# A change to a kernel

A Trainium2 kernel in raw Bass. Each change is traced through the code before it is run; then its result is given, and at the end why.

## The inputs

From the reference program:

~~~python
kernel_name = 'mk_xattn_seq_d2_seqx_r8_2ecdf2'
~~~

The reference program's inputs, by name, type and shape:

~~~text
x: float32 [64, 128, 128]
ctx_1024: float32 [64, 77, 128]
mask_Bx1xSxS2_ff0: float32 [64, 1, 128, 77]
mask_1x1xSxS2_ff0: float32 [1, 1, 128, 77]
mask_1xSxS2_bk1: bool [1, 128, 77]
L0_xattn_ln1_w: float32 [128]
L0_xattn_ln2_w: float32 [128]
L0_xattn_Wq: float32 [128, 1024]
L0_xattn_Wk: float32 [128, 256]
L0_xattn_Wv: float32 [128, 256]
L0_xattn_Wo: float32 [1024, 128]
L0_xattn_Wgate: float32 [128, 512]
L0_xattn_Wup: float32 [128, 512]
L0_xattn_Wdown: float32 [512, 128]
L1_xattn_position_encoding: float32 [1, 512, 128]
L1_xattn_content_bias: float32 [16, 64]
L1_xattn_position_bias: float32 [16, 64]
L1_xattn_segment_encoding: float32 [2, 16, 64]
L1_xattn_segment_bias: float32 [16, 64]
L1_xattn_Wq: float32 [128, 16, 64]
L1_xattn_Wk: float32 [128, 16, 64]
L1_xattn_Wv: float32 [128, 16, 64]
L1_xattn_Wr: float32 [128, 16, 64]
L1_xattn_Wo: float32 [128, 16, 64]
L1_xattn_ln1_gamma: float32 [128]
L1_xattn_ln1_beta: float32 [128]
L1_xattn_W1: float32 [128, 512]
L1_xattn_b1: float32 [512]
L1_xattn_W2: float32 [512, 128]
L1_xattn_b2: float32 [128]
L1_xattn_ln2_gamma: float32 [128]
L1_xattn_ln2_beta: float32 [128]
~~~

## The kernel

This version passes the check below. Parts that the changes do not touch are left out, as marked.

~~~python
from contextlib import ExitStack
import concourse.bass as bass
from concourse import mybir
F32 = mybir.dt.float32
U8 = mybir.dt.uint8
ALU = mybir.AluOpType
ACT = mybir.ActivationFunctionType
AX = mybir.AxisListType
B, S, C, H = 64, 128, 77, 128
NH, D = 16, 64
CC = NH // 2
GKV = 4
FF = 512
FC = FF // 128
J = S + C - 1
CW1 = C + 1
VW = D + 1
BANKS = [(0, 6), (6, 11), (11, 16)]
Z_HEADS = [(0, 3), (3, 6), (6, 9), (9, 12), (12, 15), (15, 16)]
BANK = 512
S_BANKS = (0, 1, 6, 7)
SCALE = 1.0 / 8.0
EPS0, EPS1 = 1e-6, 1e-12
def at_least(eng, sem, value):
    if isinstance(value, int) and value <= 0:
        return
    eng.wait_ge(sem, value)
def upto_last(count):
    return min(count, B) if isinstance(count, int) else count
def dma_after(sp, sem, value):
    if isinstance(value, int):
        at_least(sp, sem, value)
    else:
        sp.wait_ge(sem, value)
        sp.nop(nofuse=True)
def by_pairs(eng, first, end, step):
    with eng.Fori(first // 2, end // 2) as half:
        for k in range(2):
            step(2 * half + (first % 2 + k), (first + k) % 2)
def bcast_mid(ap, n):
    return ap.unsqueeze(1).to_broadcast([ap.shape[0], n, ap.shape[1]])
def bcast_last(ap, n):
    return ap.unsqueeze(2).to_broadcast([ap.shape[0], ap.shape[1], n])
def layer0(nc, d, x1T, ident, ps, halfneg):
    with ExitStack() as ctx:
        def sb(name, shape, dt=F32):
            return ctx.enter_context(nc.sbuf_tensor("l0_" + name, shape, dt))
        def sem(name):
            return ctx.enter_context(nc.semaphore("l0_" + name))
# ... lines 50 to 57 left out
        XC = [sb(f"XC{p}", [128, 2, H]) for p in range(2)]
        XT = [sb(f"XT{p}", [128, S]) for p in range(2)]
        CT = [sb(f"CT{p}", [128, C]) for p in range(2)]
        MK = [sb(f"MK{p}", [128, C]) for p in range(2)]
        XR = [sb(f"XR{p}", [128, H]) for p in range(2)]
# ... lines 63 to 67 left out
        KS = sb("KS", [C, GKV * D])
        KA = sb("KA", [C, GKV * D])
        KB = sb("KB", [C, GKV * D])
        VA = [sb(f"VA{p}", [C, GKV, VW]) for p in range(2)]
        QA = sb("QA", [128, NH, D])
        QB = sb("QB", [128, NH, D])
        QT = sb("QT", [128, CC, S])
        KT = sb("KT", [128, 2, C])
        P = sb("P", [128, NH, C])
        MX = sb("MX", [128, NH])
        PT = sb("PT", [C, NH, S])
        RS = sb("RS", [128, NH])
        A = sb("A", [128, NH * D])
        AT = sb("AT", [128, CC, S])
        XP = sb("XP", [128, H])
# ... lines 83 to 86 left out
        HN = sb("HN", [128, H])
        HNT = sb("HNT", [128, S])
        TH = sb("TH", [128, FF])
        SG = sb("SG", [128, FF])
        HT = sb("HT", [128, FC, S])
# ... lines 92 to 109 left out
        NW = 8
# ... lines 111 to 113 left out
            def load(b, p):
                dma_after(sp, rope_s_ready, b - 1)
                dma_after(sp, q_ready, b - 1)
                dma_after(sp, kv_ready, b - 1)
                dma_after(sp, s_masked, 2 * (b - 1))
                sp.dma_start(XC[p][:, 0, :], d["x"][b, :, :]).then_inc(x_in[p], 16)
                sp.dma_start(XC[p][0:C, 1, :], d["ctx"][b, :, :]).then_inc(x_in[p], 16)
                sp.dma_start(XT[p][:, :], d["xT"][b, :, :]).then_inc(x_in[p], 16)
                sp.dma_start(CT[p][:, :], d["ctxT"][:, b, :]).then_inc(x_in[p], 16)
                sp.dma_start(MK[p][:, :], d["mask"][b, :, :]).then_inc(x_in[p], 16)
            def load_residual(b, p):
                dma_after(sp, xp_ready, b - 1)
                sp.dma_start(XR[p][:, :], d["x"][b, :, :]).then_inc(xr_in[p], 16)
# ... lines 127 to 137 left out
            def both(b, p):
                load(b, p)
                load_residual(b, p)
            by_pairs(sp, 2, B, both)
        @block.tensor
        def _(pe):
            def project(f, p):
                at_least(pe, x_in[p], 40 * (f - p) + 80)
                at_least(pe, s_masked, 2 * f)
                for k in range(2):
                    mm = nc.tensor.matmul(ps[:, k, :], XT[p][:, :], wq[:, k * 512:(k + 1) * 512], start=True, stop=True)
                mm.then_inc(q_ready, 1)
            def project_kv(f, p):
                at_least(pe, xp_ready, f - 1)
                nc.tensor.matmul(ps[0:C, 2, :], CT[p][:, :], wkv[:, :], start=True, stop=True).then_inc(kv_ready, 1)
            def transpose_probs(m):
                at_least(pe, at_out, 2 * m)
                at_least(pe, a_ready, 3 * m)
                at_least(pe, s_masked, 2 * (m + 1))
                pe.wait_ge(p_ready, 2 * (m + 1))
                for g, bank in enumerate((3, 4, 5, 7)):
                    for n in range(4 * g, 4 * g + 4):
                        mm = nc.tensor.transpose(ps[0:C, bank, (n % 4) * S:(n % 4 + 1) * S], P[:, n, :], ident[:, :])
                    mm.then_inc(pt_ready, 1)
            def transpose_normed(e):
                pe.wait_ge(hn_ready, e + 1)
                nc.tensor.transpose(ps[:, 6, 0:S], HN[:, :], ident[:, :]).then_inc(hnt_ready, 1)
            def gate_up(e):
                pe.wait_ge(hnt_out, e + 1)
                for k in range(FC):
                    mm = nc.tensor.matmul(ps[:, 6, k * S:(k + 1) * S], wgu[:, k * 128:(k + 1) * 128], HNT[:, :],
                                          start=True, stop=True)
                mm.then_inc(gate_ready, 1)
                at_least(pe, pt_out_v, upto_last(e + 2))
                for k in range(FC):
                    mm = nc.tensor.matmul(ps[:, 7, k * S:(k + 1) * S], wgu[:, FF + k * 128:FF + (k + 1) * 128], HNT[:, :],
                                          start=True, stop=True)
                mm.then_inc(up_ready, 1)
            def weigh_values(m, p):
                pe.wait_ge(pt_out, 3 * (m + 1))
                pe.wait_ge(pt_out_v, m + 1)
                for k, (a, z) in enumerate(BANKS):
                    for n in range(a, z):
                        g = n // 4
                        mm = nc.tensor.matmul(ps[:, 3 + k, (n - a) * VW:(n - a + 1) * VW], PT[:, n, :], VA[p][:, g, :],
                                              start=True, stop=True)
                mm.then_inc(pv_ready, 1)
            def transpose_k(f):
                pe.wait_ge(kv_out, f + 1)
                pe.wait_ge(k_roped, f + 1)
                for a in range(2):
                    mm = nc.tensor.transpose(ps[:, 2, a * C:(a + 1) * C], KA[:, a * 128:(a + 1) * 128], ident[0:C, 0:C])
                mm.then_inc(kt_ready, 1)
            def transpose_q(f, k):
                if k == 0:
                    at_least(pe, silu_ready, f - 1)
                    if isinstance(f, int) and f < 2:
                        at_least(pe, s_masked, 2 * f)
                        at_least(pe, pt_out_v, f)
                    pe.wait_ge(q_roped, f + 1)
                else:
                    at_least(pe, ht_ready, f - 1)
                for c in range(4 * k, 4 * k + 4):
# ... lines 201 to 214 left out
            def transpose_attn(m):
                pe.wait_ge(a_ready, 3 * (m + 1))
                for k in range(2):
                    for c in range(4 * k, 4 * k + 4):
                        mm = nc.tensor.transpose(ps[:, 3 + k, (c % 4) * S:(c % 4 + 1) * S],
                                                 A[:, c * 128:(c + 1) * 128], ident[:, :])
                    mm.then_inc(at_ready, 1)
            def down(e):
                pe.wait_ge(ht_ready, e + 1)
                at_least(pe, q_parts, upto_last(e + 3))
                at_least(pe, s_masked, 2 * upto_last(e + 2))
                for k in range(FC):
                    nc.tensor.matmul(ps[:, 0, 0:S], wd[:, k, :], HT[:, k, :], start=(k == 0), stop=False)
                nc.tensor.matmul(ps[:, 0, 0:S], XP[:, :], ident[:, :], start=False, stop=True).then_inc(down_ready, 1)
            def project_out(m):
                pe.wait_ge(at_out, 2 * (m + 1))
                for c in range(CC):
                    mm = nc.tensor.matmul(ps[:, 2, 0:H], AT[:, c, :], wo[:, c, :], start=(c == 0), stop=(c == CC - 1))
                mm.then_inc(wo_ready, 1)
            def step(t, p, front=True, mid=True, end=True):
                if front:
                    project(t + 1, 1 - p)
                    project_kv(t + 1, 1 - p)
                if end:
                    transpose_normed(t - 1)
                if mid:
                    transpose_probs(t)
                if end:
                    gate_up(t - 1)
                if mid:
                    weigh_values(t, p)
                if front:
                    transpose_k(t + 1)
                    transpose_q(t + 1, 0)
                if end:
                    down(t - 1)
                if front:
                    transpose_q(t + 1, 1)
                    scores(t + 1)
                if mid:
                    transpose_attn(t)
                if mid:
                    project_out(t)
# ... lines 258 to 268 left out
            def kv_evict(f, p):
                act.wait_ge(rstd_ready, f + 1)
                act.wait_ge(kv_ready, f + 1)
                at_least(act, k_parts, f)
                at_least(act, pv_ready, f - 1)
                nc.scalar.activation(KS[:, :], ps[0:C, 2, 0:GKV * D], ACT.Copy, scale=rstd[p][0:C, 1:2])
                nc.scalar.activation(VA[p][:, :, 0:D], ps[0:C, 2, GKV * D:].rearrange("c (g d) -> c g d", g=GKV),
                                     ACT.Copy, scale=rstd[p][0:C, 1:2]).then_inc(kv_out, 1)
            def probs_evict(m):
                for g, bank in enumerate((3, 4, 5)):
                    act.wait_ge(pt_ready, 4 * m + g + 1)
                    if g == 0:
                        at_least(act, pv_ready, m)
                    nc.scalar.copy(PT[:, 4 * g:4 * g + 4, :], ps[0:C, bank, :].rearrange("c (n q) -> c n q", n=4)).then_inc(pt_out, 1)
            def normed_evict(e):
                act.wait_ge(hnt_ready, e + 1)
                at_least(act, up_ready, e)
                nc.scalar.copy(HNT[:, :], ps[:, 6, 0:S]).then_inc(hnt_out, 1)
            def tanh(e):
                act.wait_ge(gate_ready, e + 1)
                at_least(act, silu_ready, e)
                nc.scalar.activation(TH[:, :], ps[:, 6, :], ACT.Tanh, scale=0.5).then_inc(tanh_ready, 1)
            def k_evict(f):
                at_least(act, s_ready, 2 * f)
                act.wait_ge(kt_ready, f + 1)
                nc.scalar.copy(KT[:, :, :], ps[:, 2, 0:2 * C].rearrange("p (a c) -> p a c", a=2)).then_inc(kt_out, 1)
            def q_evict(f, k):
                act.wait_ge(qt_ready, 2 * f + k + 1)
                nc.scalar.copy(QT[:, 4 * k:4 * k + 4, :], ps[:, 6 + k, :].rearrange("c (n q) -> c n q", n=4)).then_inc(qt_out, 1)
            def exps(f):
                for k in range(2):
                    act.wait_ge(s_centred, 2 * f + k + 1)
                    nc.scalar.activation(P[:, 8 * k:8 * k + 8, :], P[:, 8 * k:8 * k + 8, :], ACT.Exp).then_inc(p_ready, 1)
            def attn_evict(m):
                at_least(act, wo_ready, m)
                for k in range(2):
                    act.wait_ge(at_ready, 2 * m + k + 1)
                    nc.scalar.copy(AT[:, 4 * k:4 * k + 4, :], ps[:, 3 + k, :].rearrange("c (n q) -> c n q", n=4)).then_inc(at_out, 1)
            def x1_evict(e):
                act.wait_ge(down_ready, e + 1)
                nc.scalar.copy(x1T[:, e, :], ps[:, 0, 0:S]).then_inc(x1t_out, 1)
            def step(t, p, front=True, mid=True, end=True):
                if front:
                    kv_evict(t + 1, 1 - p)
                if end:
                    normed_evict(t - 1)
                if mid:
                    probs_evict(t)
                if end:
                    tanh(t - 1)
                if front:
                    k_evict(t + 1)
                    q_evict(t + 1, 0)
                if end:
                    x1_evict(t - 1)
                if front:
                    q_evict(t + 1, 1)
                if mid:
                    attn_evict(t)
                if front:
                    exps(t + 1)
# ... lines 330 to 339 left out
            def mean_squares(f, p):
                at_least(dve, x_in[p], 40 * (f - p) + 80)
                at_least(dve, summed, f)
                nc.vector.tensor_tensor(sq[:, :, :], XC[p][:, :, :], XC[p][:, :, :], ALU.mult).then_inc(squared, 1)
                dve.wait_ge(squared, f + 1)
                nc.vector.tensor_reduce(ss[:, :], sq[:, :, :], AX.X, ALU.add).then_inc(summed, 1)
                dve.wait_ge(summed, f + 1)
                at_least(dve, rstd_ready, f)
                nc.vector.tensor_scalar(ms[:, :], ss[:, :], 1.0 / H, EPS0, ALU.mult, ALU.add).then_inc(mean_ready, 1)
            def scaled_rope(f, p):
                dve.wait_ge(rstd_ready, f + 1)
                at_least(dve, q_parts, f)
                nc.vector.tensor_scalar(rope_s[:, :], rope_q[:, :], rstd[p][:, 0:1], None, ALU.mult).then_inc(rope_s_ready, 1)
            def rope(f):
                dve.wait_ge(q_ready, f + 1)
                dve.wait_ge(rope_s_ready, f + 1)
                at_least(dve, qt_ready, 2 * f)
                at_least(dve, q_roped, f)
                q = ps[:, 0:2, :].rearrange("p k (n d) -> p (k n) d", d=D)
                nc.vector.tensor_tensor(QA[:, :, :], q, bcast_mid(rope_s[:, 0:D], NH), ALU.mult)
                nc.vector.tensor_tensor(QB[:, :, 0:D // 2], q[:, :, D // 2:], bcast_mid(rope_s[:, D:D + D // 2], NH), ALU.mult)
                nc.vector.tensor_tensor(QB[:, :, D // 2:], q[:, :, 0:D // 2], bcast_mid(rope_s[:, D + D // 2:], NH),
                                        ALU.mult).then_inc(q_parts, 1)
            def probs_evict(m):
                dve.wait_ge(pt_ready, 4 * (m + 1))
                at_least(dve, pv_ready, m)
                nc.vector.tensor_copy(PT[:, 12:16, :], ps[0:C, 7, :].rearrange("c (n q) -> c n q", n=4)).then_inc(pt_out_v, 1)
            def silu(e):
                dve.wait_ge(tanh_ready, e + 1)
                at_least(dve, ht_ready, e)
                nc.vector.scalar_tensor_tensor(SG[:, :], TH[:, :], 1.0, ps[:, 6, :], ALU.add, ALU.mult).then_inc(silu_ready, 1)
                dve.wait_ge(silu_ready, e + 1)
                dve.wait_ge(up_ready, e + 1)
                at_least(dve, down_ready, e)
                nc.vector.tensor_tensor(HT[:, :, :].rearrange("p k q -> p (k q)"), SG[:, :], ps[:, 7, :], ALU.mult).then_inc(ht_ready, 1)
            def normalise(m):
                dve.wait_ge(pv_ready, m + 1)
                at_least(dve, a_ready, 3 * m)
                for k, (a, z) in enumerate(BANKS):
                    o = ps[:, 3 + k, 0:(z - a) * VW].rearrange("p (n d) -> p n d", d=VW)
                    nc.vector.reciprocal(RS[:, a:z].unsqueeze(2), o[:, :, D:VW]).then_inc(sum_inv, 1)
                at_least(dve, at_ready, 2 * m)
                for k, (a, z) in enumerate(BANKS):
                    o = ps[:, 3 + k, 0:(z - a) * VW].rearrange("p (n d) -> p n d", d=VW)
                    dve.wait_ge(sum_inv, 3 * m + k + 1)
                    nc.vector.tensor_tensor(A[:, a * D:z * D].rearrange("p (n d) -> p n d", d=D), o[:, :, 0:D],
                                            bcast_last(RS[:, a:z], D), ALU.mult).then_inc(a_ready, 1)
# ... lines 387 to 413 left out
            def step(t, p, front=True, mid=True, end=True, more=True):
                if front:
                    rope(t + 1)
                if mid:
                    probs_evict(t)
                if end:
                    silu(t - 1)
                if mid:
                    normalise(t)
                if front:
                    mask_max(t + 1, 1 - p)
                    if more:
                        mean_squares(t + 2, p)
                if mid:
                    residual_norm(t, p)
                if front and more:
                    scaled_rope(t + 2, p)
# ... lines 431 to 456 left out
            def rstd_x(f, p):
                pool.wait_ge(mean_ready, f + 1)
                at_least(pool, kv_out, f - 1)
                nc.gpsimd.tensor_tensor(rstd[p][:, :], ms[:, :], halfneg[:, 0:2], ALU.pow).then_inc(rstd_ready, 1)
            def rope_sum(f):
                pool.wait_ge(q_parts, f + 1)
                nc.gpsimd.tensor_tensor(QA[:, :, :], QA[:, :, :], QB[:, :, :], ALU.add).then_inc(q_roped, 1)
# ... lines 464 to 476 left out
            def centre(f):
                for k in range(2):
                    pool.wait_ge(s_max, 2 * f + k + 1)
                    nc.gpsimd.tensor_tensor(P[:, 8 * k:8 * k + 8, :], P[:, 8 * k:8 * k + 8, :],
                                            bcast_last(MX[:, 8 * k:8 * k + 8], C), ALU.subtract).then_inc(s_centred, 1)
            def rstd_mlp(m):
                pool.wait_ge(mean2_ready, m + 1)
                at_least(pool, hn_ready, m)
                nc.gpsimd.tensor_tensor(rs2[:, :], ms2[:, :], halfneg[:, 0:1], ALU.pow).then_inc(rstd2_ready, 1)
            def step(t, p, front=True, mid=True, more=True):
                if front:
                    rope_keys(t + 1)
                    rope_sum(t + 1)
                    centre(t + 1)
                    if more:
                        rstd_x(t + 2, p)
                if mid:
                    rstd_mlp(t)
# ... lines 495 to 504 left out
def prepare1(nc, d, t, ident, ones, ps):
    MT, GM, WT, U, DW, DC, ctxT = t["MT"], t["GM"], t["WT"], t["U"], t["DW"], t["DC"], t["ctxT"]
    with ExitStack() as ctx:
        def sb(name, shape, dt=F32):
            return ctx.enter_context(nc.sbuf_tensor("pr_" + name, shape, dt))
        def sem(name):
            return ctx.enter_context(nc.semaphore("pr_" + name))
# ... lines 512 to 527 left out
        def _(sp):
            sp.dma_start(wr[:, :], d["wr1"]).then_inc(w_in, 16)
            sp.dma_start(pos[:, :], d["pos"]).then_inc(w_in, 16)
            sp.dma_start(small[:, :, :], d["small"]).then_inc(w_in, 16)
            sp.dma_start(wqT[:, :, :], d["wqT"]).then_inc(w_in, 16)
            sp.dma_start(wkT[:, :, :], d["wkT"]).then_inc(w_in, 16)
            sp.dma_start(ctxT[:, :, :], d["ctxT"]).then_inc(w_in, 16)
        @block.tensor
        def _(pe):
# ... lines 537 to 541 left out
            for n in range(NH):
                if s < 8:
                    pe.wait_ge(rs_out, s + 1)
                    pe.wait_ge(r_out, s + 1)
                else:
                    pe.wait_ge(step_out, s - 7)
                o = 64 * (n % 2)
# ... lines 549 to 598 left out
        def _(dve):
# ... lines 600 to 602 left out
            dve.wait_ge(small_out, 1)
            nc.vector.tensor_tensor(pr[:, 0, :], sbias, se0, ALU.mult)
            nc.vector.tensor_tensor(pr[:, 1, :], sbias, dse[:, :], ALU.mult).then_inc(small_out, 1)
            for c in range(CC):
                dve.wait_ge(r_ready, c + 1)
                nc.vector.tensor_scalar(rS[:, c, :], ps[:, c, 0:J], se0[:, c:c + 1], None, ALU.add).then_inc(rs_out, 1)
                nc.vector.tensor_copy(rT[:, c, :], ps[:, c, 0:J]).then_inc(r_out, 1)
            for c in range(CC):
                dve.wait_ge(r_out, c + 1)
                nc.vector.tensor_scalar(rT[:, c, :], rT[:, c, :], pb[:, c:c + 1], None, ALU.mult).then_inc(r_out, 1)
            s = 0
            for table in (GM, WT):
                for n in range(NH):
                    dve.wait_ge(step_ready, s + 1)
                    nc.vector.tensor_scalar(table[:, n, :], ps[:, s % 8, 0:J], SCALE, None, ALU.mult).then_inc(step_out, 1)
                    s += 1
            for g in range(4):
                dve.wait_ge(step_ready, s + 1)
                first = 8 * (g // 2) + g % 2
                nc.vector.tensor_scalar(MT[:, first:first + 7:2, :], ps[:, s % 8, :].rearrange("p (n h) -> p n h", n=4), SCALE, None,
                                        ALU.mult).then_inc(step_out, 1)
                s += 1
            for table in (cw, DW):
                for u in range(2):
                    dve.wait_ge(step_ready, s + 1)
                    nc.vector.tensor_scalar(table[:, u:NH:2], ps[:, s % 8, 0:CC], SCALE, None, ALU.mult).then_inc(step_out, 1)
                    s += 1
            for u in range(2):
                dve.wait_ge(step_ready, s + 1)
                nc.vector.tensor_scalar(bc[:, u:NH:2], ps[:, s % 8, 0:CC], SCALE, None, ALU.mult)
                nc.vector.tensor_scalar(DC[:, u:NH:2], ps[:, s % 8, CC:2 * CC], SCALE, None, ALU.mult).then_inc(step_out, 1)
                s += 1
            dve.wait_ge(step_out, s)
            nc.vector.tensor_tensor(WT[:, :, :], WT[:, :, :], bcast_last(bc[:, :], J), ALU.add).then_inc(consts, 1)
            dve.wait_ge(u_ready, 1)
            dve.wait_ge(dse_out, 1)
            for lo, hi, first, last in ((64, 128, 0, C), (0, 64, 1, CW1)):
                for k in range(3):
                    a, z = max(first, 26 * k), min(last, 26 * k + 26)
                    nc.vector.tensor_copy(U[lo:hi, :, a:z], ps[lo:hi, k, (a - 26 * k) * NH:(z - 26 * k) * NH]
                                          .rearrange("p (c n) -> p n c", n=NH)).then_inc(u_out, 1)
def position_terms(nc, t, bd, x1T, ps):
    GM, WT, U = t["GM"], t["WT"], t["U"]
    with ExitStack() as ctx:
        def sb(name, shape, dt=F32):
            return ctx.enter_context(nc.sbuf_tensor("pt_" + name, shape, dt))
        def sem(name):
            return ctx.enter_context(nc.semaphore("pt_" + name))
        xq = [sb(f"xq{p}", [128, 2, B]) for p in range(2)]
        ev = [sb(f"ev{p}", [128, NH, CW1]) for p in range(2)]
        xq_ready, g_ready, w_added, u_added = sem("xq_ready"), sem("g_ready"), sem("w_added"), sem("u_added")
        stored = [sem(f"stored{p}") for p in range(2)]
        block = ctx.enter_context(nc.Block())
        def loop(eng, step):
            step(0, 0)
            step(1, 1)
            by_pairs(eng, 2, S // 2, step)
        @block.scalar
        def _(act):
            def step(k, p):
                at_least(act, g_ready, 3 * (k - 1))
                nc.scalar.copy(xq[p][:, :, :], x1T[:, :, bass.ds(2 * k, 2)].rearrange("p b s -> p s b")).then_inc(xq_ready, 1)
            loop(act, step)
        @block.tensor
        def _(pe):
            def step(k, p):
                pe.wait_ge(xq_ready, k + 1)
                at_least(pe, w_added, 3 * (k - 1))
                for g, (a, z) in enumerate(BANKS):
                    nc.tensor.matmul(ps[:, 3 * p + g, 0:(z - a) * CW1], xq[p][:, :, :].rearrange("p s b -> p (s b)"),
                                     GM[:, a:z, bass.ds(S - 2 - 2 * k, CW1)], start=True, stop=True).then_inc(g_ready, 1)
            loop(pe, step)
        @block.vector
        def _(dve):
            def step(k, p):
                at_least(dve, stored[p], 16 * (k - p))
                for g, (a, z) in enumerate(BANKS):
                    dve.wait_ge(g_ready, 3 * k + g + 1)
                    nc.vector.tensor_tensor(ev[p][:, a:z, :], ps[:, 3 * p + g, 0:(z - a) * CW1].rearrange("p (n c) -> p n c", c=CW1),
                                            WT[:, a:z, bass.ds(S - 2 - 2 * k, CW1)], ALU.add).then_inc(w_added, 1)
            loop(dve, step)
        @block.gpsimd
        def _(pool):
            def step(k, p):
                pool.wait_ge(w_added, 3 * k + 3)
                nc.gpsimd.tensor_tensor(ev[p][:, :, :], ev[p][:, :, :], U[:, :, :], ALU.add).then_inc(u_added, 1)
            loop(pool, step)
        @block.sync
        def _(sp):
            def step(k, p):
                dma_after(sp, u_added, k + 1)
                for s in range(2):
                    sp.dma_start(bd[:, 2 * k + s, :], ev[p][64 * s:64 * s + 64, :, :].rearrange("b n c -> b (n c)")).then_inc(stored[p], 16)
            loop(sp, step)
            for p in range(2):
                sp.wait_ge(stored[p], 32 * (S // 4))
def layer1(nc, d, t, bd, out, x1T, ident, ps, halfneg):
    MT, DW, DC, ctxT = t["MT"], t["DW"], t["DC"], t["ctxT"]
    with ExitStack() as ctx:
        def sb(name, shape, dt=F32):
            return ctx.enter_context(nc.sbuf_tensor("l1_" + name, shape, dt))
        def sem(name):
            return ctx.enter_context(nc.semaphore("l1_" + name))
        wv = sb("wv", [128, NH * D])
        wo = sb("wo", [128, CC, H])
        w1 = sb("w1", [128, FF])
        w2 = sb("w2", [128, FC, H])
        b1 = sb("b1", [128, FC])
        rows = sb("rows", [128, 5, H])
        seg8 = sb("seg8", [128, C], U8)
        seg = sb("seg", [128, C])
        nm = sb("nm", [128, C])
        XT = [sb(f"XT{p}", [128, S]) for p in range(2)]
        CT = [sb(f"CT{p}", [128, C]) for p in range(2)]
        BD = [sb(f"BD{p}", [128, NH, CW1]) for p in range(2)]
        DS = sb("DS", [128, NH])
        T = sb("T", [128, NH, C])
        Z = sb("Z", [128, NH, 2, C])
        X1 = [sb(f"X1{p}", [128, H]) for p in range(2)]
        VA = [sb(f"VA{p}", [C, NH, VW]) for p in range(2)]
        P = sb("P", [128, NH, C])
        MX = sb("MX", [128, NH])
        PT = sb("PT", [C, NH, S])
        RS = sb("RS", [128, NH])
        A = sb("A", [128, NH * D])
        AT = sb("AT", [128, CC, S])
        Y = sb("Y", [128, 2, H])
        st = sb("st", [128, 2, 6])
        mv = sb("mv", [128, 2, 2])
        ve = sb("ve", [128, 2])
        rs = sb("rs", [128, 2])
        NRM = sb("NRM", [128, 2, H])
        Z1 = sb("Z1", [128, H])
        ZB = sb("ZB", [128, H])
        ZT = sb("ZT", [128, S])
        HT = sb("HT", [128, FC, S])
        OUT = [sb(f"OUT{p}", [128, H]) for p in range(2)]
        w_in, pads = sem("w_in"), sem("pads")
        bd_in = [sem(f"bd_in{p}") for p in range(2)]
        stored = [sem(f"stored{p}") for p in range(2)]
        names = ("seg_ready xt_ready dd_ready ds_ready t_seg t_mask t_ready z_ready z_out v_ready v_out s_ready s_added s_max "
                 "s_centred p_ready pt_ready pt_out pt_out_v pv_ready sum_inv a_ready at_ready at_out wo_ready "
                 "y_ready stat1 var1 rstd1 nrm1 z1_ready zb_ready zt_ready zt_out h_ready ht_out down_ready "
                 "w_ready stat2 var2 rstd2 nrm2 out_ready").split()
        e = {n: sem(n) for n in names}
        NW = 8
        block = ctx.enter_context(nc.Block())
        @block.sync
        def _(sp):
            def load(b, p):
                dma_after(sp, e["t_ready"], b - 1)
                v = bd[b, :, :].rearrange("(k s) e -> s k e", s=2)
                for s in range(2):
                    w = NH * CW1 - 1
                    sp.dma_start(BD[p][s:128:2, :, :].rearrange("q n c -> q (n c)")[:, 0:w], v[s, :, 1 - s:1 - s + w]).then_inc(bd_in[p], 16)
            load(0, 0)
            load(1, 1)
            for tile, n in ((wv, "wv1"), (w1, "w1"), (b1, "b1"), (seg8, "seg"), (nm, "cmask")):
                sp.dma_start(tile[:, :], d[n]).then_inc(w_in, 16)
            sp.dma_start(wo[:, :, :], d["wo1"]).then_inc(w_in, 16)
            sp.dma_start(w2[:, :, :], d["w2"]).then_inc(w_in, 16)
            sp.dma_start(rows[:, :, :], d["rows"].partition_broadcast(128)).then_inc(w_in, 16)
            def step(b, p):
                load(b, p)
                store(b - 2, p)
            def store(b, p):
                dma_after(sp, e["out_ready"], b + 1)
                sp.dma_start(out[b, :, :], OUT[p][:, :]).then_inc(stored[p], 16)
            by_pairs(sp, 2, B, step)
            store(B - 2, 0)
            store(B - 1, 1)
            for p in range(2):
                sp.wait_ge(stored[p], 16 * (B // 2))
        @block.tensor
        def _(pe):
            def rows_and_segments(f, p, rows_of=True, more=True):
                if rows_of:
                    at_least(pe, e["pt_out_v"], f)
                    at_least(pe, e["v_out"], 2 * f + 2)
                    mm = nc.tensor.transpose(ps[:, 7, 128:256], XT[p][:, :], ident[:, :])
                if more:
                    pe.wait_ge(e["xt_ready"], f + 2)
                    mm = nc.tensor.matmul(ps[:, 7, 0:NH], XT[1 - p][:, :], DW[:, :], start=True, stop=True)
                mm.then_inc(e["dd_ready"], 1)
            def fold_context(f, part):
                if part == 0:
                    at_least(pe, e["s_added"], 3 * f)
                for k in range(3):
                    if part == 1:
                        pe.wait_ge(e["z_out"], 3 * f + k + 1)
                    a, z = Z_HEADS[3 * part + k]
                    for n in range(a, z):
                        w = 2 * C
                        mm = nc.tensor.matmul(ps[:, k, (n - a) * w:(n - a + 1) * w], MT[:, n, :],
                                              ctxT[:, bass.ds(f, 2), :].rearrange("p b c -> p (b c)"), start=True, stop=True)
                    mm.then_inc(e["z_ready"], 1)
            def transpose_probs(m):
                at_least(pe, e["at_out"], 2 * m)
                at_least(pe, e["a_ready"], 3 * m)
                at_least(pe, e["w_ready"], m - 1)
                pe.wait_ge(e["v_out"], 2 * upto_last(m + 2))
                pe.wait_ge(e["p_ready"], 3 * (m + 1))
                for g, bank in enumerate((3, 4, 5, 7)):
                    for n in range(4 * g, 4 * g + 4):
                        mm = nc.tensor.transpose(ps[0:C, bank, (n % 4) * S:(n % 4 + 1) * S], P[:, n, :], ident[:, :])
                    mm.then_inc(e["pt_ready"], 1)
            def transpose_normed(b):
                pe.wait_ge(e["z1_ready"], b + 1)
                nc.tensor.transpose(ps[:, 6, 0:S], Z1[:, :], ident[:, :]).then_inc(e["zt_ready"], 1)
            def up(b):
                pe.wait_ge(e["zt_out"], b + 1)
                for k in range(FC):
                    mm = nc.tensor.matmul(ps[:, 6, k * S:(k + 1) * S], w1[:, k * 128:(k + 1) * 128], ZT[:, :], start=True, stop=True)
                mm.then_inc(e["h_ready"], 1)
            def weigh_values(m, p):
                pe.wait_ge(e["pt_out"], 3 * (m + 1))
                pe.wait_ge(e["pt_out_v"], m + 1)
                for k, (a, z) in enumerate(BANKS):
                    for n in range(a, z):
                        mm = nc.tensor.matmul(ps[:, 3 + k, (n - a) * VW:(n - a + 1) * VW], PT[:, n, :], VA[p][:, n, :],
                                              start=True, stop=True)
                mm.then_inc(e["pv_ready"], 1)
            def values(f, p):
                at_least(pe, e["w_ready"], f - 2)
                at_least(pe, e["a_ready"], 3 * (f - 1))
                pe.wait_ge(e["ds_ready"], f + 1)
                for k, bank in enumerate((5, 7)):
                    nc.tensor.matmul(ps[0:C, bank, :], CT[p][:, :], wv[:, k * 512:(k + 1) * 512], start=True, stop=True) \
                        .then_inc(e["v_ready"], 1)
            def scores(f, p):
                if p == 0:
                    pe.wait_ge(e["z_out"], 3 * f + 6)
                else:
                    pe.wait_ge(e["s_added"], 3 * f)
                for k, (a, z) in enumerate(BANKS):
                    nc.tensor.matmul(ps[:, k, 0:(z - a) * C], XT[p][:, :], Z[:, a:z, p, :],
                                     start=True, stop=True).then_inc(e["s_ready"], 1)
            def transpose_attn(m):
                pe.wait_ge(e["a_ready"], 3 * (m + 1))
                for k in range(2):
                    for c in range(4 * k, 4 * k + 4):
                        mm = nc.tensor.transpose(ps[:, 3 + k, (c % 4) * S:(c % 4 + 1) * S], A[:, c * 128:(c + 1) * 128], ident[:, :])
                    mm.then_inc(e["at_ready"], 1)
            def down(b):
                pe.wait_ge(e["ht_out"], b + 1)
                at_least(pe, e["w_ready"], b)
                for k in range(FC):
                    mm = nc.tensor.matmul(ps[:, 5, 0:H], HT[:, k, :], w2[:, k, :], start=(k == 0), stop=(k == FC - 1))
                mm.then_inc(e["down_ready"], 1)
            def project_out(m, p):
                pe.wait_ge(e["at_out"], 2 * (m + 1))
                for c in range(CC):
                    mm = nc.tensor.matmul(ps[:, 6, 0:H], AT[:, c, :], wo[:, c, :], start=(c == 0), stop=(c == CC - 1))
                mm.then_inc(e["wo_ready"], 1)
            def step(t, p, front=True, mid=True, end=True, more=True):
                if front:
                    values(t + 1, 1 - p)
                    if p == 1:
                        fold_context(t + 1, 0)
                if mid:
                    transpose_probs(t)
                if front and p == 1:
                    fold_context(t + 1, 1)
                if end:
                    transpose_normed(t - 1)
                    up(t - 1)
                if mid:
                    weigh_values(t, p)
                if front:
                    scores(t + 1, 1 - p)
                    rows_and_segments(t + 1, 1 - p, more=more)
                if mid:
                    transpose_attn(t)
                if end:
                    down(t - 1)
                if mid:
                    project_out(t, p)
            pe.wait_ge(w_in, 16 * NW)
            rows_and_segments(-1, 1, rows_of=False)
            step(-1, 1, mid=False, end=False)
            step(0, 0, end=False)
            step(1, 1)
            step(2, 0)
            by_pairs(pe, 3, B - 3, step)
            step(B - 3, 1)
            step(B - 2, 0, more=False)
            step(B - 1, 1, front=False)
            step(B, 0, front=False, mid=False)
        @block.scalar
        def _(act):
            def fetch(f, p):
                if not isinstance(f, int) or f >= 2:
                    act.wait_ge(e["dd_ready"], f)
                nc.scalar.copy(XT[p][:, :], x1T[:, f, :])
                nc.scalar.copy(CT[p][:, :], ctxT[:, f, :]).then_inc(e["xt_ready"], 1)
            def fold_evict(f, part):
                if part == 0:
                    at_least(act, e["s_ready"], 3 * f)
                for k in range(3 * part, 3 * part + 3):
                    a, z = Z_HEADS[k]
                    act.wait_ge(e["z_ready"], 3 * f + k + 1)
                    nc.scalar.copy(Z[:, a:z, :, :].rearrange("p n b c -> p (n b c)"), ps[:, k % 3, 0:(z - a) * 2 * C]) \
                        .then_inc(e["z_out"], 1)
            def probs_evict(m):
                for g, bank in enumerate((3, 4, 5)):
                    act.wait_ge(e["pt_ready"], 4 * m + g + 1)
                    if g == 0:
                        at_least(act, e["pv_ready"], m)
                    nc.scalar.copy(PT[:, 4 * g:4 * g + 4, :], ps[0:C, bank, :].rearrange("c (n q) -> c n q", n=4)).then_inc(e["pt_out"], 1)
            def normed_evict(b):
                act.wait_ge(e["zt_ready"], b + 1)
                at_least(act, e["h_ready"], b)
                nc.scalar.copy(ZT[:, :], ps[:, 6, 0:S]).then_inc(e["zt_out"], 1)
            def relu(b):
                act.wait_ge(e["h_ready"], b + 1)
                at_least(act, e["down_ready"], b)
                for k in range(FC):
                    last = nc.scalar.activation(HT[:, k, :], ps[:, 6, k * S:(k + 1) * S], ACT.Relu, bias=b1[:, k:k + 1])
                last.then_inc(e["ht_out"], 1)
            def values_evict(f, p):
                at_least(act, e["pv_ready"], f - 1)
                for k in range(2):
                    act.wait_ge(e["v_ready"], 2 * f + k + 1)
                    nc.scalar.copy(VA[p][:, 8 * k:8 * k + 8, 0:D], ps[0:C, 5 + 2 * k, :].rearrange("c (n d) -> c n d", d=D)).then_inc(e["v_out"], 1)
            def exps(f):
                for k, (a, z) in enumerate(BANKS):
                    act.wait_ge(e["s_centred"], 3 * f + k + 1)
                    nc.scalar.activation(P[:, a:z, :], P[:, a:z, :], ACT.Exp).then_inc(e["p_ready"], 1)
            def attn_evict(m):
                at_least(act, e["wo_ready"], m)
                for k in range(2):
                    act.wait_ge(e["at_ready"], 2 * m + k + 1)
                    nc.scalar.copy(AT[:, 4 * k:4 * k + 4, :], ps[:, 3 + k, :].rearrange("c (n q) -> c n q", n=4)).then_inc(e["at_out"], 1)
            def step(t, p, front=True, mid=True, end=True, more=True):
                if front and more:
                    fetch(t + 2, p)
                if front:
                    values_evict(t + 1, 1 - p)
                    if p == 1:
                        fold_evict(t + 1, 0)
                if mid:
                    probs_evict(t)
                if front and p == 1:
                    fold_evict(t + 1, 1)
                if end:
                    normed_evict(t - 1)
                    relu(t - 1)
                if mid:
                    attn_evict(t)
                if front:
                    exps(t + 1)
            act.wait_ge(pads, 1)
            act.wait_ge(w_in, 16 * NW)
            fetch(0, 0)
            step(-1, 1, mid=False, end=False)
            step(0, 0, end=False)
            step(1, 1)
            step(2, 0)
            by_pairs(act, 3, B - 3, step)
            step(B - 3, 1)
            step(B - 2, 0, more=False)
            step(B - 1, 1, front=False)
            step(B, 0, front=False, mid=False)
        @block.vector
        def _(dve):
            def rows_and_segments(f, p, rows_of=True, more=True):
                dve.wait_ge(e["dd_ready"], f + 2)
                if more:
                    at_least(dve, e["t_seg"], f + 1)
                    last = nc.vector.tensor_tensor(DS[:, :], ps[:, 7, 0:NH], DC[:, :], ALU.add)
                if rows_of:
                    at_least(dve, e["y_ready"], f - 1)
                    last = nc.vector.tensor_copy(X1[p][:, :], ps[:, 7, 128:256])
                last.then_inc(e["ds_ready"], 1)
            def probs_evict(m):
                dve.wait_ge(e["pt_ready"], 4 * (m + 1))
                at_least(dve, e["pv_ready"], m)
                nc.vector.tensor_copy(PT[:, 12:16, :], ps[0:C, 7, :].rearrange("c (n q) -> c n q", n=4)).then_inc(e["pt_out_v"], 1)
            def normalise(m):
                dve.wait_ge(e["pv_ready"], m + 1)
                at_least(dve, e["a_ready"], 3 * m)
                for k, (a, z) in enumerate(BANKS):
                    o = ps[:, 3 + k, 0:(z - a) * VW].rearrange("p (n d) -> p n d", d=VW)
                    nc.vector.reciprocal(RS[:, a:z].unsqueeze(2), o[:, :, D:VW]).then_inc(e["sum_inv"], 1)
                at_least(dve, e["at_ready"], 2 * m)
                for k, (a, z) in enumerate(BANKS):
                    o = ps[:, 3 + k, 0:(z - a) * VW].rearrange("p (n d) -> p n d", d=VW)
                    dve.wait_ge(e["sum_inv"], 3 * m + k + 1)
                    nc.vector.tensor_tensor(A[:, a * D:z * D].rearrange("p (n d) -> p n d", d=D), o[:, :, 0:D],
                                            bcast_last(RS[:, a:z], D), ALU.mult).then_inc(e["a_ready"], 1)
            def add_max(f):
                at_least(dve, e["pt_ready"], 4 * f)
                at_least(dve, e["s_centred"], 3 * f)
                dve.wait_ge(e["t_ready"], f + 1)
                for k, (a, z) in enumerate(BANKS):
                    dve.wait_ge(e["s_ready"], 3 * f + k + 1)
                    nc.vector.tensor_tensor(P[:, a:z, :], ps[:, k, 0:(z - a) * C].rearrange("p (n c) -> p n c", c=C),
                                            T[:, a:z, :], ALU.add).then_inc(e["s_added"], 1)
                for k, (a, z) in enumerate(BANKS):
                    dve.wait_ge(e["s_added"], 3 * f + k + 1)
                    nc.vector.tensor_reduce(MX[:, a:z], P[:, a:z, :], AX.X, ALU.max).then_inc(e["s_max"], 1)
                    dve.wait_ge(e["s_max"], 3 * f + k + 1)
                    nc.vector.tensor_tensor(P[:, a:z, :], P[:, a:z, :], bcast_last(MX[:, a:z], C), ALU.subtract) \
                        .then_inc(e["s_centred"], 1)
            def layer_norm(k, b, source_ready, outp, done, scale_row, shift_row):
                stat, var, rstd, nrm = (e[n + str(k + 1)] for n in ("stat", "var", "rstd", "nrm"))
                dve.wait_ge(source_ready, b + 1)
                at_least(dve, stat, 2 * b)
                nc.vector.bn_stats(st[:, k, :], Y[:, k, :]).then_inc(stat, 1)
                dve.wait_ge(stat, 2 * b + 1)
                dve.nop(nofuse=True)
                nc.vector.bn_aggr(mv[:, k, :], st[:, k, :]).then_inc(stat, 1)
                dve.wait_ge(stat, 2 * b + 2)
                nc.vector.tensor_scalar(ve[:, k:k + 1], mv[:, k, 1:2], EPS1, None, ALU.add).then_inc(var, 1)
                nc.vector.scalar_tensor_tensor(NRM[:, k, :], Y[:, k, :], mv[:, k, 0:1], rows[:, scale_row, :],
                                               ALU.subtract, ALU.mult).then_inc(nrm, 1)
                dve.wait_ge(nrm, b + 1)
                dve.wait_ge(rstd, b + 1)
                nc.vector.scalar_tensor_tensor(outp, NRM[:, k, :], rs[:, k:k + 1], rows[:, shift_row, :],
                                               ALU.mult, ALU.add).then_inc(done, 1)
            def norm1(m, p):
                dve.wait_ge(e["wo_ready"], m + 1)
                nc.vector.tensor_tensor(Y[:, 0, :], ps[:, 6, 0:H], X1[p][:, :], ALU.add).then_inc(e["y_ready"], 1)
                at_least(dve, e["zt_ready"], m)
                at_least(dve, e["zb_ready"], m)
                layer_norm(0, m, e["y_ready"], Z1[:, :], e["z1_ready"], 0, 1)
            def norm2(b, p):
                dve.wait_ge(e["down_ready"], b + 1)
                dve.wait_ge(e["zb_ready"], b + 1)
                nc.vector.tensor_tensor(Y[:, 1, :], ps[:, 5, 0:H], ZB[:, :], ALU.add).then_inc(e["w_ready"], 1)
                at_least(dve, stored[p], 8 * (b - p))
                layer_norm(1, b, e["w_ready"], OUT[p][:, :], e["out_ready"], 3, 4)
            def step(t, p, front=True, mid=True, end=True, more=True):
                if mid:
                    probs_evict(t)
                    normalise(t)
                if front:
                    add_max(t + 1)
                    rows_and_segments(t + 1, 1 - p, more=more)
                if mid:
                    norm1(t, p)
                if end:
                    norm2(t - 1, 1 - p)
            for p in range(2):
                last = nc.vector.memset(VA[p][:, :, :], 1.0)
            last.then_inc(pads, 1)
            dve.wait_ge(w_in, 16 * NW)
            nc.vector.tensor_copy(seg[:, :], seg8[:, :])
            nc.vector.tensor_scalar(nm[:, :], nm[:, :], -1e30, None, ALU.mult).then_inc(e["seg_ready"], 1)
            rows_and_segments(-1, 1, rows_of=False)
            step(-1, 1, mid=False, end=False)
            step(0, 0, end=False)
            step(1, 1)
            step(2, 0)
            by_pairs(dve, 3, B - 3, step)
            step(B - 3, 1)
            step(B - 2, 0, more=False)
            step(B - 1, 1, front=False)
            step(B, 0, front=False, mid=False)
        @block.gpsimd
        def _(pool):
            def terms(f, p):
                pool.wait_ge(e["ds_ready"], f + 1)
                at_least(pool, e["s_added"], 3 * f)
                nc.gpsimd.tensor_tensor(T[:, :, :], bcast_mid(seg[:, :], NH), bcast_last(DS[:, :], C), ALU.mult).then_inc(e["t_seg"], 1)
                pool.wait_ge(e["t_seg"], f + 1)
                nc.gpsimd.tensor_tensor(T[:, :, :], T[:, :, :], bcast_mid(nm[:, :], NH), ALU.add).then_inc(e["t_mask"], 1)
                pool.wait_ge(e["t_mask"], f + 1)
                at_least(pool, bd_in[p], 16 * (f - p) + 32)
                nc.gpsimd.tensor_tensor(T[:, :, :], T[:, :, :], BD[p][:, :, 0:C], ALU.add).then_inc(e["t_ready"], 1)
            def rstd(k, b):
                pool.wait_ge(e[f"var{k + 1}"], b + 1)
                nc.gpsimd.tensor_tensor(rs[:, k:k + 1], ve[:, k:k + 1], halfneg[:, 0:1], ALU.pow).then_inc(e[f"rstd{k + 1}"], 1)
            def residual_bias(m):
                pool.wait_ge(e["z1_ready"], m + 1)
                at_least(pool, e["w_ready"], m)
                nc.gpsimd.tensor_tensor(ZB[:, :], Z1[:, :], rows[:, 2, :], ALU.add).then_inc(e["zb_ready"], 1)
            def step(t, p, mid=True, end=True, more=True):
                if mid:
                    rstd(0, t)
                if end:
                    rstd(1, t - 1)
                if mid:
                    residual_bias(t)
                if more:
                    terms(t + 2, p)
            pool.wait_ge(w_in, 16 * NW)
            pool.wait_ge(e["seg_ready"], 1)
            terms(0, 0)
            step(-1, 1, mid=False, end=False)
            step(0, 0, end=False)
            step(1, 1)
            step(2, 0)
            by_pairs(pool, 3, B - 3, step)
            step(B - 3, 1)
            step(B - 2, 0, more=False)
            step(B - 1, 1, more=False)
            step(B, 0, mid=False, more=False)
def build(nc, d, out):
    with ExitStack() as ctx:
        def sb(name, shape, dt=F32):
            return ctx.enter_context(nc.sbuf_tensor(name, shape, dt))
        ps = ctx.enter_context(nc.psum_tensor("ps", [128, 8, BANK], F32))
        bd = nc.dram_tensor("bd_scratch", [B, S, NH * CW1], F32, kind="Internal").ap()
        ident = sb("ident", [128, 128])
        ones = sb("ones", [128, 128])
        halfneg = sb("halfneg", [128, 2])
        x1T = sb("x1T", [128, B, S])
        c_in = ctx.enter_context(nc.semaphore("c_in"))
        with nc.Block() as block:
            @block.sync
            def _(sp):
                sp.dma_start(ident[:, :], d["ident"]).then_inc(c_in, 16)
                sp.wait_ge(c_in, 16)
            @block.vector
            def _(dve):
                nc.vector.memset(ones[:, :], 1.0)
                nc.vector.memset(halfneg[:, :], -0.5)
        layer0(nc, d, x1T, ident, ps, halfneg)
        t = {"MT": sb("MT", [128, NH, H]), "DW": sb("DW", [128, NH]), "DC": sb("DC", [128, NH]), "ctxT": sb("ctxT", [128, B, C])}
        with nc.sbuf_tensor("GM", [128, NH, J], F32) as GM, nc.sbuf_tensor("WT", [128, NH, J], F32) as WT, \
                nc.sbuf_tensor("U", [128, NH, CW1], F32) as U:
            t.update(GM=GM, WT=WT, U=U)
            prepare1(nc, d, t, ident, ones, ps)
            position_terms(nc, t, bd, x1T, ps)
        layer1(nc, d, t, bd, out, x1T, ident, ps, halfneg)
def layouts(i):
    import numpy as np
    a = {k: np.asarray(v) for k, v in i.items()}
    L0, L1 = "L0_xattn_", "L1_xattn_"
    order = [8 * (s // 8) + 4 * (s % 2) + (s % 8) // 2 for s in range(NH)]
    d = {}
    d["x"] = a["x"]
    d["xT"] = a["x"].transpose(0, 2, 1)
    d["ctx"] = a["ctx_1024"]
    d["ctxT"] = a["ctx_1024"].transpose(2, 0, 1)
    d["mask"] = a["mask_Bx1xSxS2_ff0"].reshape(B, S, C)
    d["cmask"] = a["mask_1x1xSxS2_ff0"].reshape(S, C)
    d["seg"] = a["mask_1xSxS2_bk1"].reshape(S, C)
    d["wq0"] = a[L0 + "Wq"].reshape(H, NH, D)[:, order].reshape(H, NH * D)
    d["wkv0"] = np.concatenate([a[L0 + "Wk"], a[L0 + "Wv"]], axis=1)
    d["wo0"] = a[L0 + "Wo"].reshape(CC, 128, H).transpose(1, 0, 2)
    d["wgu"] = np.concatenate([a[L0 + "Wgate"], a[L0 + "Wup"]], axis=1)
    d["wd"] = a[L0 + "Wdown"].reshape(FC, 128, H).transpose(1, 0, 2)
    d["lns"] = np.stack([a[L0 + "ln1_w"], a[L0 + "ln2_w"]], axis=1)
    d["wqT"] = a[L1 + "Wq"].reshape(H, CC, 128).transpose(2, 1, 0)
    d["wkT"] = a[L1 + "Wk"].reshape(H, CC, 128).transpose(2, 1, 0)
    d["wr1"] = a[L1 + "Wr"].reshape(H, NH * D)
    d["pos"] = a[L1 + "position_encoding"][0, 1:J + 1].T
    small = [a[L1 + "content_bias"], a[L1 + "position_bias"], a[L1 + "segment_bias"],
             a[L1 + "segment_encoding"][0], a[L1 + "segment_encoding"][1]]
    d["small"] = np.stack([s.reshape(CC, 128).T for s in small], axis=1)
    d["wv1"] = a[L1 + "Wv"].reshape(H, NH * D)
    d["wo1"] = a[L1 + "Wo"].reshape(H, CC, 128).transpose(2, 1, 0)
    d["w1"] = a[L1 + "W1"]
    d["w2"] = a[L1 + "W2"].reshape(FC, 128, H).transpose(1, 0, 2)
    d["b1"] = a[L1 + "b1"].reshape(FC, 128).T
    d["rows"] = np.stack([a[L1 + n] for n in ("ln1_gamma", "ln1_beta", "b2", "ln2_gamma", "ln2_beta")])
    inv = (1.0 / 10000.0 ** (np.arange(0, D, 2, dtype=np.float32) / np.float32(D))).astype(np.float32)
    ang = np.arange(S, dtype=np.float32)[:, None] * inv[None, :]
    cos, sin = np.cos(ang), np.sin(ang)
    row = np.concatenate([cos, cos, -sin, sin], axis=1).astype(np.float32)
    d["rope"] = np.stack([row, row], axis=1)
    d["ident"] = np.eye(128, dtype=np.float32)
    return {k: np.ascontiguousarray(v) for k, v in d.items()}
def kernel(**inputs):
    import numpy as np
    import concourse.bacc as bacc
    from concourse.bass_utils import run_bass_kernel_spmd
    nc = bacc.Bacc("TRN2", target_bir_lowering=False, num_devices=1)
    arrays, d = {}, {}
    for name, a in layouts(inputs).items():
        arrays[f"in_{name}_dram"] = a
        d[name] = nc.dram_tensor(f"in_{name}_dram", a.shape, mybir.dt.from_np(a.dtype), kind="ExternalInput").ap()
    out = nc.dram_tensor("out_0_dram", (B, S, H), F32, kind="ExternalOutput").ap()
    build(nc, d, out)
    r = run_bass_kernel_spmd(nc, [arrays], core_ids=[0])
    return r.results[0]["out_0_dram"]
~~~

## The check

Each version is built for the chip and then run in the instruction-level simulator with its race detector on. The run must end, and the outputs must be finite and agree with the reference within bounds. A version can fail by a data race, a semaphore race, a deadlock, NaN or inf, wrong values, a read of memory that it has not written, or a refusal by the build. The simulator fills memory that was never written with NaN and refuses most reads of bytes that still belong to an earlier tile.

## Change 1, to the kernel above

~~~diff
--- before.py
+++ after.py
@@ -800,9 +800,10 @@
                 at_least(pe, e["at_out"], 2 * m)
                 at_least(pe, e["a_ready"], 3 * m)
                 at_least(pe, e["w_ready"], m - 1)
-                pe.wait_ge(e["v_out"], 2 * upto_last(m + 2))
                 pe.wait_ge(e["p_ready"], 3 * (m + 1))
                 for g, bank in enumerate((3, 4, 5, 7)):
+                    if g >= 2:
+                        pe.wait_ge(e["v_out"], min(2 * m + g + 1, 2 * B) if isinstance(m, int) else 2 * m + g + 1)
                     for n in range(4 * g, 4 * g + 4):
                         mm = nc.tensor.transpose(ps[0:C, bank, (n % 4) * S:(n % 4 + 1) * S], P[:, n, :], ident[:, :])
                     mm.then_inc(e["pt_ready"], 1)
@@ -1026,10 +1027,11 @@
                 at_least(dve, e["zt_ready"], m)
                 at_least(dve, e["zb_ready"], m)
                 layer_norm(0, m, e["y_ready"], Z1[:, :], e["z1_ready"], 0, 1)
-            def norm2(b, p):
+            def mlp_residual(b):
                 dve.wait_ge(e["down_ready"], b + 1)
                 dve.wait_ge(e["zb_ready"], b + 1)
                 nc.vector.tensor_tensor(Y[:, 1, :], ps[:, 5, 0:H], ZB[:, :], ALU.add).then_inc(e["w_ready"], 1)
+            def norm2(b, p):
                 at_least(dve, stored[p], 8 * (b - p))
                 layer_norm(1, b, e["w_ready"], OUT[p][:, :], e["out_ready"], 3, 4)
             def step(t, p, front=True, mid=True, end=True, more=True):
@@ -1038,6 +1040,9 @@
                     normalise(t)
                 if front:
                     add_max(t + 1)
+                if end:
+                    mlp_residual(t - 1)
+                if front:
                     rows_and_segments(t + 1, 1 - p, more=more)
                 if mid:
                     norm1(t, p)
~~~

### Trace

1. The diff, hunk by hunk.
 - Layer 1 `transpose_probs`: the entry wait on `v_out` goes. Waits on `v_out` appear before g = 2 (bank 5) and g = 3 (bank 7), capped at 2*B for an integer m.
 - `norm2` is split. `mlp_residual(b)` holds the waits on `down_ready` and `zb_ready`, the read of `ps[:, 5, 0:H]` and `ZB`, the write of `Y[:, 1, :]`, and the `w_ready` increment.
 - DVE `step` runs `mlp_residual(t - 1)` after `add_max(t + 1)`, ahead of `rows_and_segments(t + 1)` and `norm1(t)`.

2. Are the new thresholds right? `values_evict(f)` raises `v_out` to 2f+1 after bank 5 and 2f+2 after bank 7. PE step t issues `values(t + 1)` before `transpose_probs(t)`. For m = 0 the last eviction is f = 1: bank 5 gives 3, bank 7 gives 4. The code waits for 3 at g = 2 and 4 at g = 3. For m = 20 the numbers are 43 and 44, again f = 21. For m = 63, min(129, 128) and min(130, 128) are both 128, the final total. Loop values of m reach only 60, so no cap is needed there. Thresholds match.

3. Do banks 3 and 4 lose protection? Their previous readers are `normalise(m-1)` (`a_ready` 3m) and `attn_evict(m-1)` (`at_out` 2m); both waits remain at entry. `values` never writes banks 3 or 4. At m = 0 earlier users belong to an earlier Block. ACT may now read bank 5 or 7 while PE writes 3 or 4, and it may read 7 while PE writes 5. The Trainium skill's PSUM page reports different banks running clean.

4. Does anything else lean on the removed wait? The read of P has `p_ready` 3(m+1). `weigh_values` reads `VA[p]`, evicted by `v_out` 2m+2, and g = 3 has passed 2m+4, or at m = 63 the final total 128. `rows_and_segments(t+1)` keeps its own `v_out` 2t+4.

5. Can PE and ACT lock? PE issues g = 0, 1 and then stops for `v_out`. ACT runs `values_evict(t+1)` ahead of `probs_evict(t)`, needing only `v_ready` and an older `pv_ready`, both already produced. Then `probs_evict(t)` takes `pt_ready` 4t+1 onwards. No cycle.

6. Does DVE at `mlp_residual(t-1)` block its own producer? It needs `down_ready` t. In PE step t, `down(t-1)` follows several calls:
 - `scores(t+1)` needs `z_out` or `s_added` from earlier work.
 - `rows_and_segments(t+1)` needs `pt_out_v` t+1, issued earlier in DVE step t, and `xt_ready` t+3. `fetch(t+2)` needs `dd_ready` t+2, given by `rows_and_segments(t)` one PE step before.
 - `transpose_attn(t)` needs `a_ready` 3(t+1) from `normalise(t)`, earlier.
 - `down(t-1)` needs `w_ready` t-1 and `ht_out` t. ACT's `relu(t-1)` precedes `attn_evict(t)` and rests on `z1_ready` t from the previous DVE step.
 None needs `ds_ready` t+3; `values(t+2)` is the first to want it.

7. Is `zb_ready` t reachable? Pool step t-1 passes `rstd(0,t-1)` and `rstd(1,t-2)`, whose `var` increments come in DVE step t-1. `residual_bias(t-1)` needs `z1_ready` t and `w_ready` t-1, also earlier. `terms(t+1)`, needed by `add_max(t+1)`, takes `ds_ready` t+2 from `rows_and_segments(t)`. At t = 1, `down(0)` and `residual_bias(0)` exist. At t = 64 only the end parts run, so residual 63 precedes `norm2(63)`.

8. Is bank 5 safe at the new time? `down` follows `a_ready` 3(t+1), after the bank 5 reads of `normalise(t)`. The DVE read waits for `down_ready` t. The next writer, `values(t+2)`, waits for `w_ready` t, raised by this read. `transpose_probs(t+1)` waits for t also.

9. Could `Y[:, 1, :]` or ZB be overwritten too early? The readers of `Y[:, 1, :]` in layer_norm(1, t-2) are `bn_stats` and the op that writes `NRM`. DVE waited on `stat2` and `nrm2` for both. The move adds no unfinished reader, and `norm1(t)` uses `Y[:, 0, :]`. `residual_bias(t)` overwrites ZB only after `w_ready` t, so it follows the read. `norm2` still waits for `w_ready` b+1.

10. What of the delayed `rows_and_segments`? Bank 7 stays untouched until `values(t+2)` passes `ds_ready` t+3. `X1` waits on `y_ready` t, and DS on `t_seg` t+2, unchanged. Operands of the moved add are the same: one PSUM input, one SBUF input.

11. Every suspicion closed. `ps[:, 5, 0:H]` read ahead of `norm1(t)` is the riskiest access, ordered by `dve.wait_ge(e["down_ready"], b + 1)` and released through `w_ready`. The left-out lines do not touch layer 1's changed chain. The forecast is a pass.

Verdict before the run: it passes the check (chance of passing: 94 in 100).

### Result

The version failed with a data race.

~~~text
PsumBankConflict: PSUM bank conflict (core 0): PE WRITE(ps) and the earlier DVE READ(ps) both use PSUM bank 7, partitions 0-31, and nothing orders them: the earlier instruction is DVE instruction #3770 and engine PE is only synchronized with DVE instructions through #3769.
Prior Instruction I-4627 : DVE TensorCopy wait:S[l1_y_ready]>=62 out=[dt.float32@l1_X11_set:[[128, 128], [1, 128]]] in=[dt.float32@ps_set+3712:[[4096, 128], [1, 128]]]  update:S[l1_ds_ready]++1
Current Instruction I-3585 :  PE Matmult wait:S[l1_v_out]>=128 out=[dt.float32@ps_set+3584:[[4096, 77], [1, 128]]] in=[dt.float32@ident_set:[[128, 128], [1, 128]], dt.float32@l1_P_set+924:[[1232, 128], [1, 77]]] start_tensor_calc=True stop_tensor_calc=True is_transpose=True tile_size=(128, 128) tile_position=(0, 0) 
~~~

## Trying a fix

PE's transpose into bank 7 (`P` offset 924 = 12 * 77, so n = 12) waits for `v_out` 128. DVE #3770, waiting for `y_ready` 62, is the `X1[1]` copy of `rows_and_segments(63)`. It raises `ds_ready` to 65. For smaller m, `values(m + 1)` waits for `ds_ready` m+2 first; at m = 63 `front=False` drops that call. Before the change `w_ready` 62 covered the copy, because `norm2(61)` followed it in DVE step 62. Now `mlp_residual(61)` raises `w_ready` 62 before the copy, and `p_ready` covers only `add_max(63)`. A repair must order bank 7's transposes after this read. Waiting for `ds_ready` m+2 at g = 3 names that reader and keeps the early residual; the other printed `w_ready` waits have direct counts for their readers.

~~~diff
--- before.py
+++ after.py
@@ -805,4 +805,6 @@
                     if g >= 2:
                         pe.wait_ge(e["v_out"], min(2 * m + g + 1, 2 * B) if isinstance(m, int) else 2 * m + g + 1)
+                    if g == 3:
+                        pe.wait_ge(e["ds_ready"], m + 2)
                     for n in range(4 * g, 4 * g + 4):
                         mm = nc.tensor.transpose(ps[0:C, bank, (n % 4) * S:(n % 4 + 1) * S], P[:, n, :], ident[:, :])
~~~

`ds_ready` gets one increment for each f from -1 to 63, so its total is 65, exactly what m = 63 needs. DVE raises it in step 62, relying only on PE work issued before `transpose_probs(63)`, so no cycle forms. For smaller m, `values(m + 1)` already passed the same count. The residual risk is a second reader that leaned on the old place of `w_ready`; the recount of banks 5 to 7, `ZB` and `Y` finds none. Chance of passing: 93 in 100.

The patched version passed the check.

The run confirms that the added order removes the reported conflict and that no second fault shows; the patched version was not run on a chip. It cures the fault. For smaller m the wait is already met, so it adds no new order there. It gives up only the last trip's overlap of bank 7 transposes with the `X1` copy. Moving `mlp_residual` after `rows_and_segments` would also mend it, but takes back part of the change.

## Why change 1 failed

The deciding rule, in the message and the Trainium skill's PSUM page, is that PE and DVE accesses to one bank and quadrant need ordering, even at different columns. Before the change the last trip had that order only through the place of `norm2`'s residual add after the copy. On a chip an overlap raises `PSUM_COLLISION` and can corrupt `X1`. Whether this timing overlaps there is not run.

The trace in hindsight. Step 10 went wrong: "Bank 7 stays untouched until `values(t+2)` passes `ds_ready` t+3." `transpose_probs(t+1)` also writes bank 7. Its cover, in a middle trip, is that `values(t+2)` stands before it on PE. For t = 62 that call would be in PE step 63, where `front=False` removes it, a last trip the step never ran.

Step 6 carries the same gap in "`values(t+2)` is the first to want it", since for t = 62 no such call exists. It also passes over Pool's `terms(t + 2)`, which waits for `ds_ready` t+3 in Pool step t. Its conclusion that `mlp_residual(t-1)` does not block its own producer holds.

Step 8 came close. It noted that `transpose_probs(t+1)` waits for `w_ready` t, but applied this only to bank 5. It did not ask what else the old place of that increment had ordered.

Listing the waits of `transpose_probs(63)` would have shown it: `at_out` 126, `a_ready` 189, `w_ready` 62, `p_ready` 192 and `v_out` 128 at both g = 2 and g = 3. None follows the f = 63 copy once `w_ready` 62 comes first. Step 2 holds, and so does the bank 5 order of step 8: at t = 62 the next writer is `transpose_probs(63)`, which waits for `w_ready` 62.

To carry over. When a semaphore increment moves ahead of other instructions on its engine, list every wait on it and check what those skipped instructions still have to order them, including in the last trip where `front=False` drops calls whose waits gave the cover.
